# A change to a kernel

A Trainium2 kernel in raw Bass. Each change is traced through the code before it is run; then its result is given, and at the end why.

## The inputs

The reference program's inputs, by name, type and shape:

~~~text
x: float32 [4, 1024, 256]
ctx_1024: float32 [4, 77, 256]
L0_xattn_W: float32 [256, 256]
L0_xattn_b: float32 [256]
L0_ffn_w_router: float32 [256, 8]
L0_ffn_w1: float32 [8, 256, 1024]
L0_ffn_b1: float32 [8, 1024]
L0_ffn_w2: float32 [8, 1024, 256]
L0_ffn_b2: float32 [8, 256]
L1_xattn_Wk: float32 [256, 256]
L1_xattn_Wv: float32 [256, 256]
L1_xattn_bv: float32 [256]
L1_xattn_Wq: float32 [256, 256]
L1_xattn_bq: float32 [256]
L1_xattn_Wo: float32 [256, 256]
L1_xattn_bo: float32 [256]
L1_ffn_w_gate: float32 [1024, 256]
L1_ffn_w_up: float32 [1024, 256]
L1_ffn_w_down: float32 [256, 1024]
~~~

## The kernel

This version passes the check below. Parts that the changes do not touch are left out, as marked.

~~~python
from contextlib import ExitStack
import concourse.bass as bass
from concourse import mybir
ALU = mybir.AluOpType
ACT = mybir.ActivationFunctionType
AX = mybir.AxisListType
F32 = mybir.dt.float32
F16 = mybir.dt.float16
BF16 = mybir.dt.bfloat16
I32 = mybir.dt.int32
U32 = mybir.dt.uint32
P = 128
B, S, D = 4, 1024, 256
M = 77
E, TOP, H = 8, 2, 1024
KD, KH = D // P, H // P
TOK = B * S
ST, TJ = 2, 4
TILES = TOK // P
BLK = 256
NBLK = TOK * TOP // BLK + E - 1
REGION = TOK + BLK
NROW = 3 * KD + E * KH
LN_EPS = 1e-5
Q_EPS = 1e-5
STAGES = 4
MAGIC = 1.5 * 2.0 ** 23
class Order:
    def __init__(self, eng, sem):
        self.eng, self.sem, self.n = eng, sem, 0
    def did(self, instruction):
        self.n += 1
        instruction.then_inc(self.sem, 1)
    def sync(self):
        if self.n:
            self.eng.wait_ge(self.sem, self.n)
    def clear(self):
        self.sync()
        self.eng.sem_clear(self.sem)
        self.n = 0
def build(nc, x, ctx_in, w0, b0, wr, w1, b1, w2, b2, wk, wv, bv, wq, bq, wo, bo, wg, wu, wd, out):
# ... lines 42 to 44 left out
    sent = nc.dram_tensor("sent", (E * REGION, 2 * D), F16, kind="Internal").ap()
    made = nc.dram_tensor("made", (NBLK * BLK, D), F32, kind="Internal").ap()
    with ExitStack() as keep:
        def sb(name, shape, dt, stack=keep):
            return stack.enter_context(nc.sbuf_tensor(name, shape, dt))
        def sem(name):
            return keep.enter_context(nc.semaphore(name))
        def pair(name):
            return [sem(f"{name}{s}") for s in range(ST)]
        def pair_sb(name, shape, dt, stack):
            return [sb(f"{name}{s}", shape, dt, stack) for s in range(ST)]
        ps = keep.enter_context(nc.psum_tensor("ps", [P, 8, 512], F32))
        ident = sb("ident", [P, P], F32)
        ident16 = sb("ident16", [P, P], F16)
        identb = sb("identb", [P, P], BF16)
        ones = sb("ones", [P, P], F32)
        onesb = sb("onesb", [P, P], BF16)
        before = sb("before", [P, P], BF16)
# ... lines 63 to 65 left out
        ctx_sb = sb("ctx_sb", [M, B, D], F32)
        g0 = sb("g0", [P, KD, B * M], F32)
        c0 = sb("c0", [1, B * M], F32)
        g1 = sb("g1", [P, KD, B * M], F32)
        c1 = sb("c1", [1, B * M], F32)
        vo = sb("vo", [M, B, D], F32)
        bcols = sb("bcols", [P, NROW], F32)
        expert = sb("expert", [P, TILES * TOP], F32)
        weight = sb("weight", [P, TILES * TOP], F32)
        rank = sb("rank", [P, TILES * TOP], F32)
        y_slot = sb("y_slot", [P, TILES * TOP], U32)
        prior = sb("prior", [P, TJ + 1, E], BF16)
# ... lines 78 to 83 stand in the diff
        w2h = sb("w2h", [P, E * KH, D], F16, s12)
        w2l = sb("w2l", [P, E * KH, D], F16, s12)
        s0 = ExitStack()
# ... lines 87 to 97 left out
        ctxT = sb("ctxT", [P, KD, B * M], F32, s0)
        eoT = sb("eoT", [P, KD, B * M], F32, s0)
        kpT = sb("kpT", [P, KD, B * M], F32, s0)
        vpT = sb("vpT", [P, KD, B * M], F32, s0)
# ... lines 102 to 109 left out
        stage = [sb(f"stage{n}", [P, 1024], F32, s1) for n in range(STAGES)]
# ... lines 111 to 119 left out
        ex2 = pair_sb("ex2", [P, TJ * TOP], F32, s1)
        hot = pair_sb("hot", [P, TJ * TOP, E], F32, s1)
        picks = pair_sb("picks", [P, TJ, E], BF16, s1)
        pri = pair_sb("pri", [P, TJ, E], BF16, s1)
        prod = pair_sb("prod", [P, TJ * TOP, E], F32, s1)
        rk2 = pair_sb("rk2", [P, TJ * TOP], F32, s1)
# ... lines 126 to 143 stand in the diff
        bxT = sb("bxT", [P, 2 * KD, BLK], F16, s2)
        hid = sb("hid", [P, KH, BLK], F32, s2)
        hidh = sb("hidh", [P, KH, BLK], F16, s2)
        hidl = sb("hidl", [P, KH, BLK], F16, s2)
        by = sb("by", [P, 2, D], F32, s2)
        b2_sb = sb("b2_sb", [P, E, D], F32, s2)
        s2.close()
        s12.close()
        s3 = ExitStack()
        gy = sb("gy", [P, TJ * TOP, D], F32, s3)
# ... lines 154 to 167 stand in the diff
        pr3 = pair_sb("pr3", [P, TJ, M], F32, s3)
        prT3 = pair_sb("prT3", [M, TJ * P], F32, s3)
        stat3 = pair_sb("stat3", [P, TJ, 6], F32, s3)
        mv3 = pair_sb("mv3", [P, TJ, 2], F32, s3)
        nt3 = pair_sb("nt3", [P, 5, TJ], F32, s3)
        nmax3 = pair_sb("nmax3", [P, TJ], F32, s3)
        esum3 = pair_sb("esum3", [P, TJ], F32, s3)
        rinv3 = pair_sb("rinv3", [P, TJ], F32, s3)
        xmax = pair_sb("xmax", [P, TJ], F32, s3)
        xscale = pair_sb("xscale", [P, TJ], F32, s3)
        hfac = pair_sb("hfac", [P, 2, TJ], F32, s3)
        xq = pair_sb("xq", [P, TJ, D], BF16, s3)
        xqT = pair_sb("xqT", [P, KD, TJ * P], BF16, s3)
        relu = [sb(f"relu{n}", [P, H], F32, s3) for n in range(2)]
        hh = pair_sb("hh", [P, H], F32, s3)
        hr = pair_sb("hr", [P, H], F32, s3)
        hq = pair_sb("hq", [P, H], BF16, s3)
        hqT = pair_sb("hqT", [P, KH, P], BF16, s3)
        hm = pair_sb("hm", [P, 5, TJ], F32, s3)
        xo = pair_sb("xo", [P, TJ, D], F32, s3)
        s3.close()
        consts_made, pool_order, vec_order = sem("consts_made"), sem("pool_order"), sem("vec_order")
        ctx_in_sem, weights_in = sem("ctx_loaded"), sem("weights_loaded")
        setup_mm, setup_out, act_order = sem("setup_mm"), sem("setup_out"), sem("act_order")
        stage_full, high_done, low_done = (
            [sem(f"{name}{n}") for n in range(STAGES)] for name in ("stage_full", "high_done", "low_done"))
        x_in, ln1, xT1_mm, xT1, score_mm, score_max, probs = (
            pair(n) for n in ("x_in", "ln1", "xT1_mm", "xT1", "score_mm", "score_max", "probs"))
        probsT_mm, probsT, attn_mm, x1_made, x1_out, ln2 = (
            pair(n) for n in ("probsT_mm", "probsT", "attn_mm", "x1_made", "x1_out", "ln2"))
        xT2_mm, xT2, logit_mm, logit_max, gates, picked, rank_mm, placed, rows_sent = (
            pair(n) for n in ("xT2_mm", "xT2", "logit_mm", "logit_max", "gates", "picked", "rank_mm",
                              "placed", "rows_sent"))
        rows_free, ln1_rstd, ln2_rstd = pair("rows_free"), pair("ln1_rstd"), pair("ln2_rstd")
        zeros_made, count_mm, tables, pads_sent = sem("zeros_made"), sem("count_mm"), sem("tables"), sem("pads_sent")
        y_placed = sem("y_placed")
# ... lines 204 to 210 stand in the diff
        x1_in, x2_made, ln3_guess, ln3_rstd, ln3, xT3_mm, xT3_made, score3_mm, score3_max, probs3 = (
            pair(n) for n in ("x1_in", "x2_made", "ln3_guess", "ln3_rstd", "ln3", "xT3_mm", "xT3_made",
                              "score3_mm", "score3_max", "probs3"))
# ... lines 214 to 216 left out
        gate_mm, up_mm, relu_made, relu2_made, h_made, h_scale, h_round, hq_made, hqT_mm, hqT_made, down_mm = (
            sem(n) for n in ("gate_mm", "up_mm", "relu_made", "relu2_made", "h_made", "h_scale", "h_round", "hq_made",
                             "hqT_mm", "hqT_made", "down_mm"))
        xo_made, out_done = sem("xo_made"), pair("out_done")
        SMALL = 16 * 11
        SENT = 16 * TJ * TOP * B
        def bank_wide(s):
            return ps[:, 4 * s:4 * s + 2, :]
        def bank_c(s):
            return ps[:, 4 * s + 2, :]
        def bank_d(s):
            return ps[:, 4 * s + 3, :]
        def by_tile(ap, width):
            return ap.rearrange("p (j m) -> p j m", j=TJ)[:, :, 0:width]
        gate_ps = ps[:, 0:2, :].rearrange("p a n -> p (a n)")
        up_ps = ps[:, 2:4, :].rearrange("p a n -> p (a n)")
        turned_ps = ps[:, 4, :].bitcast(BF16)
        down_ps = ps[:, 5, 0:D]
        attn_ps = ps[:, 6:8, :]
        def phase1(unit, loop, start=None):
            if start:
                start()
            with loop(0, B - 1) as b:
                unit((b, 0), (b, 1), (b + 1, 0))
                unit((b, 1), (b + 1, 0), (b + 1, 1))
            unit((B - 1, 0), (B - 1, 1), None)
            unit((B - 1, 1), None, None)
        def phase3(unit, loop, start=None):
            if start:
                start()
            def nth(u, b=0):
                return (b + u // ST, u % ST) if not isinstance(b, int) or 0 <= b * ST + u < B * ST else None
# ... lines 249 to 251 left out
            with loop(0, B - 2) as b:
                unit_at(1, b)
                unit_at(2, b)
            for u in range(B * ST - 3, B * ST):
                unit_at(u)
        def tile_no(b, s, j):
            return b * (ST * TJ) + (s * TJ + j)
        def token_rows(rows_ap, b, s):
            return rows_ap[bass.ds(b * S + s * TJ * P, TJ * P), :].rearrange("(j p) d -> p j d", p=P)
        def block_rows(rows_ap, row):
            return rows_ap[bass.ds(row, BLK), :].rearrange("(h p) c -> p h c", p=P)
# ... lines 263 to 266 left out
                return bass.ds(e * KD + half, 1)
            return bass.ds(e * KH + half * (KH // 2), KH // 2)
        def staged(n, which):
# ... lines 270 to 275 stand in the diff
                sp.sem_inc(x1_out[s], 16)
            for n in range(STAGES):
                sp.sem_inc(low_done[n], 1)
# ... lines 279 to 281 left out
            for n, src in enumerate((b0, bq, bv)):
# ... lines 283 to 288 left out
            def load_x(b, s):
                sp.wait_ge(x1_out[s], 16 * b + 16)
                sp.dma_start(xa[s][:], token_rows(x_rows, b, s)).then_inc(x_in[s], 16)
            def load_piece(b, n):
                e_off, which, half = stage_piece(n)
                sp.wait_ge(low_done[n % STAGES], b * (8 // STAGES) + n // STAGES + 1)
# ... lines 295 to 298 left out
                sp.dma_start(staged(n, which), src).then_inc(stage_full[n % STAGES], 16)
            def sp_unit(routing, attention, first):
                b, s = routing
# ... lines 302 to 304 left out
                sp.dma_start(token_rows(x1_rows, b, s), xa[s][:]).then_inc(x1_out[s], 16)
# ... lines 306 to 308 left out
                load_piece(b, 4 * s + 2)
                load_piece(b, 4 * s + 3)
            def sp_start():
# ... lines 312 to 322 stand in the diff
            sp.wait_ge(y_placed, 1)
            def load_block(n):
                row = sp.value_load(block_row[0:1, bass.ds(n, 1)], min_val=0, max_val=E * REGION - BLK)
                sp.dma_start(bx[:], block_rows(sent, row)).then_inc(bx_in, 16)
            load_block(0)
            sp.dma_start(b2_sb[:].rearrange("p e n -> p (e n)"),
                         b2.rearrange("(a e) n -> a (e n)", a=1).to_broadcast([P, E * D])).then_inc(b2_in, 16)
            with sp.Fori(0, NBLK) as n:
                sp.wait_ge(bxT_mm, n + 1)
# ... lines 332 to 351 stand in the diff
            def x1_of(b, s):
                sp.dma_start(xe[s][:], token_rows(x1_rows, b, s)).then_inc(x1_in[s], 16)
            def sp_start():
# ... lines 355 to 363 left out
            outputs(B - 1, ST - 1)
            for s in range(ST):
                sp.wait_ge(out_done[s], 16 * B + 16)
        @block.gpsimd
        def _(pool):
            g = nc.gpsimd
            o = Order(pool, pool_order)
            g.memset(ident[:], 0.0)
            g.memset(before[:], 1.0)
            g.memset(ones[:], 1.0)
            g.memset(onesb[:], 1.0)
            g.memset(magic[:], MAGIC)
            g.memset(prior[:], 0.0)
            o.did(g.iota(iota8[:], [[1, E]], base=0, channel_multiplier=0, allow_small_or_imprecise_dtypes=True))
            o.sync()
            g.affine_select(out=ident[:], in_=ident[:], compare_op=ALU.not_equal, fill=1.0,
                            base=0, pattern=[[-1, P]], channel_multiplier=1)
            o.did(g.affine_select(out=before[:], in_=before[:], compare_op=ALU.is_gt, fill=0.0,
                                  base=0, pattern=[[1, P]], channel_multiplier=-1))
            o.sync()
            g.tensor_copy(ident16[:], ident[:])
# ... lines 385 to 390 stand in the diff
            def low_half(b, n):
                e_off, which, half = stage_piece(n)
                at = weight_at(which, half, b * 2 + e_off)
                hi, lo = ((w1h, w1l), (w2h, w2l))[which]
                pool.wait_ge(high_done[n % STAGES], b * (8 // STAGES) + n // STAGES + 1)
                g.tensor_tensor(lo[:, at, :], staged(n, which), hi[:, at, :], ALU.subtract)\
                 .then_inc(low_done[n % STAGES], 1)
            def send(s, ns):
                for n in ns:
                    g.indirect_dma_start(sent, bass.IndirectOffsetOnAxis(x_slot[s][:, n:n + 1], 0),
                                         rows[s][:, n // TOP, :], None).then_inc(rows_sent[s], 16)
            def pool_unit1(routing, attention, first):
                b, s = routing
# ... lines 404 to 406 left out
                pool.reg_add(turn[s], turn[s], 1)
                send(s, range(0, TJ * TOP // 2))
                low_half(b, 4 * s + 2)
                low_half(b, 4 * s + 3)
                send(s, range(TJ * TOP // 2, TJ * TOP))
# ... lines 412 to 425 stand in the diff
                pool.reg_add(counts[key], counts[key], step)
            for key, step in [("y_in", 16 * TJ * TOP), ("round", 1)] + \
                    [(f"{n}{s}", 16 if n == "x1" else 1) for n in ("x1", "g3", "g4") for s in range(ST)]:
                counts[key] = pool.alloc_register(f"next_{key}")
                pool.reg_mov(counts[key], step)
            def step(instruction):
                o.did(instruction)
                o.sync()
            def newton(b, s, guess, key, done):
                awaited(guess, 1, f"{key}{s}", b, b + 1)
                y, minus_half, t, off = (nt3[s][:, n, :] for n in (1, 2, 3, 4))
                for _ in range(3):
                    step(g.tensor_tensor(t, y, y, ALU.mult))
                    step(g.tensor_tensor(t, t, minus_half, ALU.mult))
                    step(g.tensor_scalar(t, t, 1.5, None, ALU.add))
                    step(g.tensor_tensor(y, y, t, ALU.mult))
                step(g.tensor_tensor(t, y, mv3[s][:, :, 0], ALU.mult))
                g.tensor_scalar(off, t, -1.0, None, ALU.mult).then_inc(done, 1)
            def places(b, s):
                at = bass.ds(b * (ST * TJ * TOP) + s * TJ * TOP, TJ * TOP)
                g.tensor_copy(y_wt[:], weight[:, at])
                step(g.tensor_copy(y_idx[:], y_slot[:, at]))
            def gather(ns):
                for n in ns:
                    g.indirect_dma_start(gy[:, n, :], None, made,
                                         bass.IndirectOffsetOnAxis(y_idx[:, n:n + 1], 0)).then_inc(y_in, 16)
            def weighted(b, s):
                awaited(y_in, 16 * TJ * TOP, "y_in", b, b * ST + s + 1)
                weights = y_wt[:].rearrange("p (n o) -> p n o", o=1).broadcast_to([P, TJ * TOP, D])
                step(g.tensor_tensor(gy[:], gy[:], weights, ALU.mult))
            def summed(b, s):
                both = gy[:].rearrange("p (j k) n -> p j k n", k=TOP)
                step(g.tensor_tensor(both[:, :, 0, :], both[:, :, 0, :], both[:, :, 1, :], ALU.add))
                awaited(x1_in[s], 16, f"x1{s}", b, b + 1)
                g.tensor_tensor(xe[s][:], xe[s][:], both[:, :, 0, :], ALU.add).then_inc(x2_made[s], 1)
# ... lines 461 to 466 stand in the diff
            def pool_unit(b, s, before_, second, first, prep):
                if prep:
                    places(*prep)
                    gather(range(0, TJ * TOP // 2))
                if first:
                    newton(*first, ln3_guess[s], "g3", ln3_rstd[s])
                if prep:
                    gather(range(TJ * TOP // 2, TJ * TOP))
# ... lines 475 to 479 left out
                if first or second:
                    o.clear()
            def pool_start():
                prepared(0, 0)
                newton(0, 0, ln3_guess[0], "g3", ln3_rstd[0])
                o.clear()
# ... lines 486 to 488 left out
                o.clear()
                prepared(1, 0)
                o.clear()
            phase3(pool_unit, pool.Fori, pool_start)
        @block.scalar
        def _(act):
            a = nc.scalar
            BM = B * M
# ... lines 497 to 499 left out
            def two_pieces(bank):
                return ps[:, bank, :].rearrange("p (k n) -> p k n", k=KD)
            act.wait_ge(weights_in, SMALL)
            out_of(1, ctxT[:], ps[:, 0:2, 0:BM])
# ... lines 504 to 521 left out
            a.activation(c0[:], ps[0:1, 6, 0:BM], ACT.Copy).then_inc(setup_out, 1)
            act.wait_ge(setup_mm, 11)
            a.activation(g1[:], ps[:, 2:4, 0:BM], ACT.Copy, scale=scale)
            a.activation(c1[:], ps[0:1, 7, 0:BM], ACT.Copy, scale=scale).then_inc(setup_out, 1)
            for h in range(2):
                out_of(12 + h, vo[:, 2 * h:2 * h + 2, :], ps[0:M, 4 + h, :].rearrange("p (b n) -> p b n", b=2))
            def high_half(b, n):
                e_off, which, half = stage_piece(n)
                at = weight_at(which, half, b * 2 + e_off)
                act.wait_ge(stage_full[n % STAGES], 16 * (b * (8 // STAGES) + n // STAGES) + 16)
                a.activation((w1h, w2h)[which][:, at, :], staged(n, which), ACT.Copy).then_inc(high_done[n % STAGES], 1)
# ... lines 533 to 564 left out
            def act_unit1(routing, attention, first):
                b, s = routing
# ... lines 567 to 581 left out
            def act_start1():
                norm1(0, 0)
                xT1_out(0, 0)
                exps1(0, 0)
# ... lines 586 to 591 stand in the diff
                act.wait_ge(rows_sent[s], SENT)
            with act.Fori(0, NBLK) as n:
                e = act.value_load(block_expert[0:1, bass.ds(n, 1)], min_val=0, max_val=E - 1)
                for c in range(KH):
                    act.wait_ge(hid_mm, KH * n + c + 1)
                    bias = bcols[:, bass.ds(e * KH + (3 * KD + c), 1)]
# ... lines 598 to 609 stand in the diff
            def xT3_out(b, s):
                act.wait_ge(xT3_mm[s], b + 1)
                a.activation(xT3[s][:], attn_ps, ACT.Copy).then_inc(xT3_made[s], 1)
# ... lines 613 to 670 left out
        def _(dve):
# ... lines 672 to 677 left out
            def row_factors(src, stat_, mv_, nt_, done):
# ... lines 679 to 701 left out
                v.scalar_tensor_tensor(off, mv_[:, :, 0], -1.0, y, ALU.mult, ALU.mult).then_inc(done, 1)
            def neg_max(dst, src, done):
                v.tensor_reduce(dst[:], src, AX.X, ALU.max, negate=True).then_inc(done, 1)
            dve.wait_ge(consts_made, 1)
# ... lines 706 to 734 left out
            def picked_experts(b, s):
                dve.wait_ge(gates[s], b + 1)
                o.did(v.reciprocal(rinv[s][:], esum[s][:]))
                o.sync()
                o.did(v.tensor_tensor(pe_[s][:], pe_[s][:], rinv[s][:].unsqueeze(2).to_broadcast([P, TJ, E]),
                                      ALU.mult))
                o.sync()
                for j in range(TJ):
                    last = v.max(top[s][:, j, :], pe_[s][:, j, :])
                o.did(last)
                o.sync()
                for j in range(TJ):
                    last = v.max_index(topi[s][:, j, :], top[s][:, j, :], pe_[s][:, j, :])
                o.did(last)
                o.sync()
                at = bass.ds((b * ST + s) * TJ * TOP, TJ * TOP)
                v.tensor_copy(weight[:, at].rearrange("p (j k) -> p j k", k=TOP), top[s][:, :, 0:TOP])
                o.did(v.tensor_copy(ex2[s][:].rearrange("p (j k) -> p j k", k=TOP), topi[s][:, :, 0:TOP]))
                o.sync()
                v.tensor_copy(expert[:, at], ex2[s][:])
                o.did(v.tensor_tensor(hot[s][:], iota8[:].unsqueeze(1).to_broadcast([P, TJ * TOP, E]),
                                      ex2[s][:].unsqueeze(2).to_broadcast([P, TJ * TOP, E]), ALU.is_equal))
                o.sync()
                pairs = hot[s][:].rearrange("p (j k) e -> p j k e", k=TOP)
                o.did(v.tensor_tensor(picks[s][:], pairs[:, :, 0, :], pairs[:, :, 1, :], ALU.add))
                for j in range(TJ):
                    o.sync()
                    o.did(v.tensor_tensor(prior[:, j + 1, :], prior[:, j, :], picks[s][:, j, :], ALU.add))
                o.sync()
                o.did(v.tensor_copy(pri[s][:], prior[:, 0:TJ, :]))
                o.sync()
                v.tensor_copy(prior[:, 0, :], prior[:, TJ, :]).then_inc(picked[s], 1)
            def places(b, s):
                dve.wait_ge(rank_mm[s], b + 1)
                ranks = bank_c(s)[:, 64:64 + TJ * E].rearrange("p (j e) -> p j e", j=TJ)
                o.did(v.tensor_tensor(prod[s][:].rearrange("p (j k) e -> p j k e", k=TOP),
                                      hot[s][:].rearrange("p (j k) e -> p j k e", k=TOP),
                                      ranks.unsqueeze(2).to_broadcast([P, TJ, TOP, E]), ALU.mult))
                o.sync()
                o.did(v.tensor_reduce(rk2[s][:], prod[s][:], AX.X, ALU.add))
                o.sync()
                at = bass.ds((b * ST + s) * TJ * TOP, TJ * TOP)
                o.did(v.tensor_copy(rank[:, at], rk2[s][:]))
                v.scalar_tensor_tensor(x_slot[s][:], ex2[s][:], float(REGION), rk2[s][:], ALU.mult, ALU.add)\
                 .then_inc(placed[s], 1)
            def dve_unit1(routing, attention, first):
                second_norm(*routing)
                sent_rows(*routing)
                if attention:
                    max1(*attention)
# ... lines 785 to 793 stand in the diff
                first_norm(0, 0)
                first_norm(0, 1)
                max1(0, 0)
                x1(0, 0)
                o.clear()
            phase1(dve_unit1, dve.Fori, dve_start1)
            def step(instruction):
# ... lines 801 to 808 stand in the diff
            step(v.memset(cum[:], 0.0))
            for e in range(E):
                step(v.tensor_tensor(cum[:, e + 1:e + 2], cum[:, e:e + 1], nb[:, e:e + 1], ALU.add))
            step(v.tensor_scalar(bexp[:, 0:1], cum[0:1, E:E + 1], 1.0, None, ALU.subtract))
            step(v.tensor_scalar(bnum[:], bnum[:], bexp[:, 0:1], None, ALU.min))
            NB1 = NBLK + 1
            step(v.tensor_tensor(bcmp[:], cum[0:1, 1:E + 1].unsqueeze(1).to_broadcast([1, NB1, E]),
                                 bnum[:].unsqueeze(2).to_broadcast([1, NB1, E]), ALU.is_le))
            v.tensor_reduce(bexp[:], bcmp[:], AX.X, ALU.add)
            step(v.tensor_tensor(bcnt[:], bcmp[:], nb[0:1, :].unsqueeze(1).to_broadcast([1, NB1, E]), ALU.mult))
            step(v.tensor_reduce(bcum[:], bcnt[:], AX.X, ALU.add))
# ... lines 820 to 826 stand in the diff
            step(v.tensor_tensor(yhot[:], iota8[:].unsqueeze(1).to_broadcast([P, NP_, E]),
                                 expert[:].unsqueeze(2).to_broadcast([P, NP_, E]), ALU.is_equal))
            step(v.tensor_tensor(yhot[:], yhot[:], cum[:, 0:E].unsqueeze(1).to_broadcast([P, NP_, E]), ALU.mult))
# ... lines 830 to 835 stand in the diff
                 .then_inc(bxT_made, 1)
            transposed_block(0)
            dve.wait_ge(b2_in, 16)
            o.clear()
            with dve.Fori(0, NBLK) as n:
                e = dve.value_load(block_expert[0:1, bass.ds(n, 1)], min_val=0, max_val=E - 1)
                for c in range(0, KH, 2):
                    dve.wait_ge(hid_made, KH * n + c + 2)
                    o.did(v.tensor_copy(hidh[:, c:c + 2, :], hid[:, c:c + 2, :]))
                    o.sync()
                    v.tensor_tensor(hidl[:, c:c + 2, :], hid[:, c:c + 2, :], hidh[:, c:c + 2, :], ALU.subtract)\
# ... lines 847 to 849 left out
                for h in range(2):
                    dve.wait_ge(by_mm, 2 * n + h + 1)
                    v.tensor_tensor(by[:, h, :], ps[:, 4 + h, 0:D],
                                    b2_sb[:, bass.ds(e, 1), :].rearrange("p a n -> p (a n)"), ALU.add)\
# ... lines 854 to 867 stand in the diff
                    if n < 2:
                        last = v.tensor_copy((wgT, wuT)[n][:, k, :], src)
                    else:
# ... lines 871 to 876 stand in the diff
                step(last)
                for j in range(TJ):
                    last = v.bn_aggr(mv3[s][:, j, :], stat3[s][:, j, :])
                step(last)
                ve, y, minus_half, t = (nt3[s][:, n, :] for n in range(4))
                step(v.tensor_scalar(ve, mv3[s][:, :, 1], LN_EPS, None, ALU.add))
                v.tensor_scalar(minus_half, ve, -0.5, None, ALU.mult)
                step(v.tensor_scalar(t.bitcast(I32), ve.bitcast(I32), 1, None, ALU.logical_shift_right))
                v.tensor_scalar(y.bitcast(I32), t.bitcast(I32), -1.0, float(0x5F3759DF), ALU.mult, ALU.add)\
                 .then_inc(done[s], 1)
            def ln3_stats(b, s):
                dve.wait_ge(x2_made[s], b + 1)
                stats(xe[s], s, ln3_guess)
# ... lines 890 to 892 left out
            def x3(b, s):
                dve.wait_ge(probs3[s], b + 1)
                o.did(v.reciprocal(rinv3[s][:], esum3[s][:]))
# ... lines 896 to 898 left out
                for j in range(TJ):
                    last = v.scalar_tensor_tensor(xc[s][:, j, :], out4[:, j, :], rinv3[s][:, j:j + 1],
                                                  xe[s][:, j, :], ALU.mult, ALU.add)
# ... lines 902 to 905 left out
            def row_scales(b, s):
                dve.wait_ge(ln4[s], b + 1)
                step(v.tensor_reduce(xmax[s][:], xn3[s][:], AX.X, ALU.max, apply_absolute_value=True))
                step(v.tensor_scalar(xmax[s][:], xmax[s][:], Q_EPS, None, ALU.max))
                step(v.reciprocal(xscale[s][:], xmax[s][:]))
                step(v.tensor_scalar(xscale[s][:], xscale[s][:], 127.0, None, ALU.mult))
                for j in range(TJ):
                    last = v.tensor_scalar(xn3[s][:, j, :], xn3[s][:, j, :], xscale[s][:, j:j + 1], MAGIC,
                                           ALU.mult, ALU.add)
                o.did(last)
            def row_integers(b, s):
                o.sync()
                v.tensor_scalar(xq[s][:], xn3[s][:], MAGIC, None, ALU.subtract).then_inc(xq_made[s], 1)
# ... lines 919 to 922 left out
            def x4(b, s, j):
                dve.wait_ge(down_mm, tile_no(b, s, j) + 1)
                v.scalar_tensor_tensor(xo[s][:, j, :], down_ps, hm[s][:, 4, j:j + 1], xc[s][:, j, :],
                                       ALU.mult, ALU.add).then_inc(xo_made, 1)
            def dve_unit(b, s, before_, second, first, prep):
                for j in range(TJ):
# ... lines 929 to 936 left out
                    v.tensor_tensor(hh[j % 2][:], relu[j % 2][:], up_ps, ALU.mult).then_inc(h_made, 1)
# ... lines 938 to 940 left out
                    step(v.tensor_scalar(lim, top_, hfac[s][:, 0, j:j + 1], Q_EPS, ALU.mult, ALU.max))
                    step(v.reciprocal(inv, lim))
                    v.tensor_scalar(fac, inv, 127.0, hfac[s][:, 0, j:j + 1], ALU.mult, ALU.mult).then_inc(h_scale, 1)
                    o.did(v.tensor_scalar(back, lim, 1.0 / 127.0, wmean[:, 2:3], ALU.mult, ALU.mult))
# ... lines 945 to 955 left out
                    v.tensor_scalar(hq[j % 2][:], hr[j % 2][:], MAGIC, None, ALU.subtract).then_inc(hq_made, 1)
                    if j == 1 and second:
                        ln4_stats(*second)
                    if j == 2 and second:
                        row_scales(*second)
# ... lines 961 to 966 stand in the diff
                ln4_stats(0, 0)
                ln3_stats(0, 1)
                row_scales(0, 0)
                row_integers(0, 0)
                max3(0, 1)
                o.clear()
            phase3(dve_unit, dve.Fori, dve_start)
            x4(B - 1, ST - 1, TJ - 1)
        @block.tensor
        def _(pe):
            BM = B * M
            for s in range(ST):
                pe.sem_inc(placed[s], 1)
            pe.sem_inc(by_made, 1)
            def mm(out_, lhsT, rhs, first, last):
                return nc.tensor.matmul(out_, lhsT, rhs, start=first, stop=last)
            def tr(out_, in_, identity):
                return nc.tensor.matmul(out_, in_, identity, start=True, stop=True, is_transpose=True)
            pe.wait_ge(consts_made, 1)
            pe.wait_ge(ctx_in_sem, 16)
            for k in range(KD):
                for b in range(B):
                    last = tr(ps[:, k, b * M:(b + 1) * M], ctx_sb[:, b, k * P:(k + 1) * P], ident[0:M, 0:M])
            last.then_inc(setup_mm, 1)
            pe.wait_ge(weights_in, SMALL)
            tr(ps[:, 6, 0:NROW], bcols_in[:], ident[0:NROW, 0:NROW]).then_inc(setup_mm, 1)
            for n, w in enumerate((w0_sb, wk_sb, wv_sb, wo_sb)):
                for k in range(KD):
                    for c in range(KD):
                        last = tr(ps[:, 2 + n, k * D + c * P:k * D + (c + 1) * P], w[:, c, k * P:(k + 1) * P], ident[:])
                last.then_inc(setup_mm, 1)
            def product(bank, w, rhs):
                for m in range(KD):
                    for k in range(KD):
                        last = mm(ps[:, bank + m, 0:BM], w[:, k, m * P:(m + 1) * P], rhs[:, k, :], k == 0, k == KD - 1)
# ... lines 1002 to 1027 left out
            def scores(bank, b, xT_, g_, c_):
                at = bass.ds(b * M, M)
# ... lines 1030 to 1060 left out
            def logits(b, s):
                pe.wait_ge(xT2[s], b + 1)
                for j in range(TJ):
                    for k in range(KD):
                        last = mm(bank_c(s)[:, j * E:(j + 1) * E], xT[s][:, k, j * P:(j + 1) * P], wr_sb[:, k, :],
                                  k == 0, k == KD - 1)
                last.then_inc(logit_mm[s], 1)
            def ranks(b, s):
                pe.wait_ge(picked[s], b + 1)
                dst = bank_c(s)[:, 64:64 + TJ * E]
                mm(dst, before[:], picks[s][:].rearrange("p j e -> p (j e)"), True, False)
                mm(dst, onesb[:], pri[s][:].rearrange("p j e -> p (j e)"), False, True).then_inc(rank_mm[s], 1)
            def pe_unit1(routing, attention, first):
# ... lines 1074 to 1076 left out
                turn2(*routing)
                if attention:
                    turn_probs1(*attention)
                logits(*routing)
                if attention:
                    attend1(*attention)
                ranks(*routing)
            def pe_start1():
                turn1(0, 0)
                scores1(0, 0)
                turn_probs1(0, 0)
                attend1(0, 0)
            phase1(pe_unit1, pe.Fori, pe_start1)
# ... lines 1090 to 1095 stand in the diff
            def transpose_block(n):
                pe.wait_ge(bx_in, 16 * n + 16)
                bank = ps[:, 6, :].bitcast(F16).rearrange("p (c n) -> p c n", c=2 * KD)
                for h in range(2):
                    for c in range(2 * KD):
                        last = tr(bank[:, c, h * P:(h + 1) * P], bx[:, h, c * P:(c + 1) * P], ident16[:])
                last.then_inc(bxT_mm, 1)
            transpose_block(0)
            with pe.Fori(0, NBLK) as n:
                e = pe.value_load(block_expert[0:1, bass.ds(n, 1)], min_val=0, max_val=E - 1)
                pe.wait_ge(bxT_made, n + 1)
                for c in range(KH):
                    if c >= 4:
                        pe.wait_ge(hid_made, KH * n + c - 3)
                    dst = ps[:, c % 4, 0:BLK]
                    cols = slice(c * P, (c + 1) * P)
                    for k in range(KD):
                        hi = w1h[:, bass.ds(e * KD + k, 1), cols].rearrange("p a n -> p (a n)")
                        lo = w1l[:, bass.ds(e * KD + k, 1), cols].rearrange("p a n -> p (a n)")
                        mm(dst, hi, bxT[:, k, :], k == 0, False)
                        mm(dst, hi, bxT[:, KD + k, :], False, False)
                        last = mm(dst, lo, bxT[:, k, :], False, k == KD - 1)
                    last.then_inc(hid_mm, 1)
                transpose_block(n + 1)
                pe.wait_ge(by_made, 2 * n + 1)
                for h in range(2):
                    dst = ps[:, 4 + h, 0:D]
                    rows_ = slice(h * P, (h + 1) * P)
                    for c in range(KH):
                        if h == 0 and c % 2 == 0:
                            pe.wait_ge(hid_split, KH // 2 * n + c // 2 + 1)
                        hi = w2h[:, bass.ds(e * KH + c, 1), :].rearrange("p a n -> p (a n)")
                        lo = w2l[:, bass.ds(e * KH + c, 1), :].rearrange("p a n -> p (a n)")
                        mm(dst, hidh[:, c, rows_], hi, c == 0, False)
# ... lines 1130 to 1150 stand in the diff
                pe.wait_ge(ln3[s], b + 1)
                transposed_tiles(s, xn3[s], ident[:], attn_ps).then_inc(xT3_mm[s], 1)
            def scores3(b, s):
# ... lines 1154 to 1161 left out
            def turn_integers(b, s):
                pe.wait_ge(xq_made[s], b + 1)
                transposed_tiles(s, xq[s], identb[:], turned_ps.rearrange("p (k n) -> p k n", k=KD))\
                    .then_inc(xqT_mm[s], 1)
            def turn_hidden(t, j):
                pe.wait_ge(hq_made, t + 1)
                for c in range(KH):
                    last = tr(turned_ps[:, c * P:(c + 1) * P], hq[j % 2][:, c * P:(c + 1) * P], identb[:])
                last.then_inc(hqT_mm, 1)
            def down(t, j):
# ... lines 1172 to 1174 left out
                for c in range(KH):
                    last = mm(down_ps, hqT[j % 2][:, c, :], wdT[:, c, :], c == 0, c == KH - 1)
                last.then_inc(down_mm, 1)
            def widened(dst, w, s, j):
                for half in range(2):
                    n = slice(half * 512, half * 512 + 512)
                    for k in range(KD):
                        last = mm(dst[:, n], xqT[s][:, k, j * P:(j + 1) * P], w[:, k, n], k == 0, k == KD - 1)
# ... lines 1183 to 1247 left out
~~~

## The check

Each version is built for the chip and then run in the instruction-level simulator with its race detector on. The run must end, and the outputs must be finite and agree with the reference within bounds. A version can fail by a data race, a semaphore race, a deadlock, NaN or inf, wrong values, a read of memory that it has not written, or a refusal by the build. The simulator fills memory that was never written with NaN and refuses most reads of bytes that still belong to an earlier tile.

## Change 1, to the kernel above

~~~diff
--- before.py
+++ after.py
@@ -78,6 +78,11 @@
         block_expert = sb("block_expert", [1, NBLK + 1], I32)
         block_row = sb("block_row", [1, NBLK + 1], I32)
         pad_row = sb("pad_row", [1, E], I32)
+        bnum = sb("bnum", [1, NBLK + 1], F32)
+        prow = sb("prow", [1, E], F32)
+        tsum = sb("tsum", [P, 3], F32)
+        tscale = sb("tscale", [P, 3], F32)
+        wmean = sb("wmean", [P, 3], F32)
         s12 = ExitStack()
         w1h = sb("w1h", [P, E * KD, H], F16, s12)
         w1l = sb("w1l", [P, E * KD, H], F16, s12)
@@ -126,18 +131,20 @@
         x_slot = pair_sb("x_slot", [P, TJ * TOP], U32, s1)
         zrow = sb("zrow", [P, 2, 2 * D], F16, s1)
         s1.close()
+        tern = [sb(f"tern{n}", [P, H // P * D], F32, s12) for n in range(3)]
+        ternq = [sb("ternq", [P, H // P * D], BF16, s12)[:]]
+        ternq += [tern[0][:].bitcast(BF16)[:, n * H // P * D:(n + 1) * H // P * D] for n in range(2)]
         st = ExitStack()
+        sb("still_sent", [P, 12 * 1024], mybir.dt.uint8, st)
         cnt = sb("cnt", [P, E], F32, st)
         nb = sb("nb", [P, E], F32, st)
         cum = sb("cum", [P, E + 1], F32, st)
         yhot = sb("yhot", [P, TILES * TOP, E], F32, st)
         ybase = sb("ybase", [P, TILES * TOP], F32, st)
-        bnum = sb("bnum", [1, NBLK + 1], F32, st)
         bcmp = sb("bcmp", [1, NBLK + 1, E], F32, st)
         bcnt = sb("bcnt", [1, NBLK + 1, E], F32, st)
         bexp = sb("bexp", [1, NBLK + 1], F32, st)
         bcum = sb("bcum", [1, NBLK + 1], F32, st)
-        prow = sb("prow", [1, E], F32, st)
         st.close()
         s2 = ExitStack()
         bx = sb("bx", [P, 2, 2 * D], F16, s2)
@@ -154,14 +161,9 @@
         y_idx = sb("y_idx", [P, TJ * TOP], U32, s3)
         y_wt = sb("y_wt", [P, TJ * TOP], F32, s3)
         xe = pair_sb("xe", [P, TJ, D], F32, s3)
-        tern = [sb(f"tern{n}", [P, H // P * D], F32, s3) for n in range(2)]
-        ternq = [sb(f"ternq{n}", [P, H // P * D], BF16, s3) for n in range(2)]
         wgT = sb("wgT", [P, KD, H], BF16, s3)
         wuT = sb("wuT", [P, KD, H], BF16, s3)
         wdT = sb("wdT", [P, KH, D], BF16, s3)
-        tsum = sb("tsum", [P, 3], F32, s3)
-        tscale = sb("tscale", [P, 3], F32, s3)
-        wmean = sb("wmean", [P, 3], F32, s3)
         xc = pair_sb("xc", [P, TJ, D], F32, s3)
         xn3 = pair_sb("xn3", [P, TJ, D], F32, s3)
         xT3 = pair_sb("xT3", [P, KD, TJ * P], F32, s3)
@@ -204,7 +206,8 @@
         bx_in, bxT_mm, bxT_made = sem("bx_in"), sem("bxT_mm"), sem("bxT_made")
         hid_mm, hid_made, hid_split = sem("hid_mm"), sem("hid_made"), sem("hid_split")
         b2_in, by_mm, by_made, by_out = sem("b2_in"), sem("by_mm"), sem("by_made"), sem("by_out")
-        tern_in = [sem(f"tern_in{n}") for n in range(2)]
+        tern_in = [sem(f"tern_in{n}") for n in range(3)]
+        pads_placed, tern_scaled = sem("pads_placed"), sem("tern_scaled")
         tern_sum, tern_total, tern_quant, tern_T, tern_out = (
             sem(n) for n in ("tern_sum", "tern_total", "tern_quant", "tern_T", "tern_out"))
         y_in, pool_order3 = sem("y_in"), sem("pool_order3")
@@ -270,6 +273,12 @@
             k = 1 if which == 0 else KH // 2
             return stage[n % STAGES][:].rearrange("p (k c) -> p k c", k=k)
         block = keep.enter_context(nc.Block())
+        def pads(eng, experts):
+            eng.wait_ge(zeros_made, 1)
+            eng.wait_ge(pads_placed, 1)
+            for e in experts:
+                row = eng.value_load(pad_row[0:1, e:e + 1], min_val=0, max_val=E * REGION - BLK)
+                eng.dma_start(block_rows(sent, row), zrow[:]).then_inc(pads_sent, 16)
         @block.sync
         def _(sp):
             for s in range(ST):
@@ -312,11 +321,14 @@
                 for s in range(ST):
                     load_x(0, s)
             phase1(sp_unit, sp.Fori, sp_start)
-            sp.wait_ge(zeros_made, 1)
-            sp.wait_ge(tables, 1)
-            for e in range(E):
-                row = sp.value_load(pad_row[0:1, e:e + 1], min_val=0, max_val=E * REGION - BLK)
-                sp.dma_start(block_rows(sent, row), zrow[:]).then_inc(pads_sent, 16)
+            for s in range(ST):
+                sp.wait_ge(x1_out[s], 16 * B + 16)
+                sp.wait_ge(picked[s], B)
+            for n, w in enumerate((wg, wu, wd)):
+                c = H // P if n < 2 else KD
+                sp.dma_start(tern[n][:].rearrange("p (c n) -> p c n", c=c), w.rearrange("(c p) n -> p c n", p=P))\
+                  .then_inc(tern_in[n], 16)
+            pads(sp, range(0, E // 2))
             for s in range(ST):
                 sp.wait_ge(rows_sent[s], SENT)
             sp.wait_ge(pads_sent, 16 * E)
@@ -332,20 +344,9 @@
                 load_block(n + 1)
                 sp.wait_ge(by_made, 2 * n + 3)
                 sp.dma_start(block_rows(made, n * BLK), by[:]).then_inc(by_out, 16)
-            for s in range(ST):
-                sp.wait_ge(x1_out[s], 16 * B + 16)
             sp.wait_ge(by_out, 16 * NBLK + 16)
-            tern_src = [w.rearrange("(c p) n -> p c n", p=P) for w in (wg, wu, wd)]
-            def load_ternary(n):
-                c = H // P if n < 2 else KD
-                sp.dma_start(tern[n % 2][:].rearrange("p (c n) -> p c n", c=c), tern_src[n])\
-                  .then_inc(tern_in[n % 2], 16)
-            load_ternary(0)
-            load_ternary(1)
             for s in range(ST):
                 sp.dma_start(xe[s][:], token_rows(x1_rows, 0, s)).then_inc(x1_in[s], 16)
-            sp.wait_ge(tern_quant, 1)
-            load_ternary(2)
             def outputs(b, s):
                 sp.wait_ge(xo_made, tile_no(b, s, TJ - 1) + 1)
                 sp.dma_start(token_rows(out_rows, b, s), xo[s][:]).then_inc(out_done[s], 16)
@@ -385,6 +386,9 @@
             g.tensor_copy(identb[:], ident[:]).then_inc(consts_made, 1)
             pool.wait_ge(setup_out, 13)
             g.memset(zrow[:], 0.0).then_inc(zeros_made, 1)
+            g.iota(bnum[:], [[1, NBLK + 1]], base=0, channel_multiplier=0, allow_small_or_imprecise_dtypes=True)
+            g.iota(prow[:], [[REGION, E]], base=0, channel_multiplier=0, allow_small_or_imprecise_dtypes=True)\
+             .then_inc(consts_made, 1)
             turn = [pool.alloc_register(f"turn{s}") for s in range(ST)]
             for s in range(ST):
                 pool.reg_mov(turn[s], 2)
@@ -412,14 +416,18 @@
                 pool.wait_ge(rows_sent[s], 16 * TJ * TOP * b + 16 * TJ * TOP)
                 pool.sem_inc(rows_free[s], 1)
             phase1(pool_unit1, pool.Fori)
-            for s in range(ST):
-                pool.wait_ge(rows_sent[s], SENT)
-                pool.wait_ge(x1_out[s], 16 * B + 16)
-            g.iota(bnum[:], [[1, NBLK + 1]], base=0, channel_multiplier=0, allow_small_or_imprecise_dtypes=True)
-            g.iota(prow[:], [[REGION, E]], base=0, channel_multiplier=0, allow_small_or_imprecise_dtypes=True)\
-             .then_inc(consts_made, 1)
+            o = Order(pool, pool_order3)
+            pool.wait_ge(tern_scaled, 1)
+            for n in range(3):
+                w = tern[n][:]
+                o.did(g.tensor_scalar(w, w, tscale[:, n:n + 1], MAGIC, ALU.mult, ALU.add))
+                o.sync()
+                o.did(g.tensor_scalar(w, w, MAGIC - 1.0, MAGIC + 1.0, ALU.max, ALU.min))
+                o.sync()
+                g.tensor_scalar(ternq[n], w, MAGIC, None, ALU.subtract).then_inc(tern_quant, 1)
+                pool.wait_ge(tern_quant, n + 1)
+            o.clear()
             pool.wait_ge(by_out, 16 * NBLK + 16)
-            o = Order(pool, pool_order3)
             counts = {}
             def awaited(signal, step, key, b, nth):
                 pool.wait_ge(signal, step * nth if isinstance(b, int) else counts[key])
@@ -461,6 +469,11 @@
             def prepared(b, s):
                 places(b, s)
                 gather(range(TJ * TOP))
+                if (b, s) == (0, 0):
+                    pool.wait_ge(x2_made[s], 1)
+                    pool.reg_add(counts["y_in"], counts["y_in"], 16 * TJ * TOP)
+                    pool.reg_add(counts["x10"], counts["x10"], 16)
+                    return
                 weighted(b, s)
                 summed(b, s)
                 pool.wait_ge(x2_made[s], b + 1)
@@ -586,6 +599,12 @@
                 probsT_out(0, 0)
                 norm1(0, 1)
             phase1(act_unit1, act.Fori, act_start1)
+            for n in range(3):
+                act.wait_ge(tern_in[n], 16)
+                if n:
+                    act.wait_ge(tern_sum, n)
+                a.activation(ternq[0], tern[n][:], ACT.Abs, accum_out=tsum[:, n:n + 1]).then_inc(tern_sum, 1)
+            pads(act, range(E // 2, E))
             act.wait_ge(y_placed, 1)
             act.wait_ge(tables, 1)
             for s in range(ST):
@@ -598,12 +617,6 @@
                     act.wait_ge(tables, 1)
                     a.activation(hid[:, c, :], ps[:, c % 4, 0:BLK], ACT.Gelu_apprx_tanh, bias=bias)\
                      .then_inc(hid_made, 1)
-            for n in range(3):
-                act.wait_ge(tern_in[n % 2], 16 * (n // 2 + 1))
-                if n == 2:
-                    act.wait_ge(tern_T, 1)
-                a.activation(ternq[n % 2][:], tern[n % 2][:], ACT.Abs, accum_out=tsum[:, n:n + 1])\
-                 .then_inc(tern_sum, 1)
             def normalised(b, s, rstd, done):
                 act.wait_ge(rstd[s], b + 1)
                 scaled_rows(xn3[s], (xe if rstd is ln3_rstd else xc)[s], nt3[s], done[s])
@@ -785,9 +798,9 @@
                 if first:
                     first_norm(*first)
                 gate_max(*routing)
+                picked_experts(*routing)
                 if attention:
                     x1(*attention)
-                picked_experts(*routing)
                 places(*routing)
                 o.clear()
             def dve_start1():
@@ -801,8 +814,11 @@
                 o.did(instruction)
                 o.sync()
             dve.wait_ge(consts_made, 2)
+            for n in range(2):
+                dve.wait_ge(low_done[n], 8 // STAGES * B + 1)
             dve.wait_ge(count_mm, 1)
             step(v.tensor_copy(cnt[:], ps[:, 0, 0:E]))
+            v.tensor_tensor(pad_row[:], prow[:], cnt[0:1, :], ALU.add).then_inc(pads_placed, 1)
             step(v.tensor_scalar(nb[:], cnt[:], 1.0 / BLK, 0.5 - 0.5 / BLK, ALU.mult, ALU.add))
             step(v.tensor_scalar(nb[:], nb[:], MAGIC, None, ALU.add))
             step(v.tensor_scalar(nb[:], nb[:], MAGIC, None, ALU.subtract))
@@ -820,7 +836,6 @@
             v.tensor_copy(block_expert[:], bexp[:])
             step(v.tensor_tensor(bnum[:], bnum[:], bcum[:], ALU.subtract))
             step(v.tensor_scalar(bnum[:], bnum[:], float(BLK), None, ALU.mult))
-            v.tensor_tensor(pad_row[:], prow[:], cnt[0:1, :], ALU.add)
             v.scalar_tensor_tensor(block_row[:], bexp[:], float(REGION), bnum[:], ALU.mult, ALU.add)\
              .then_inc(tables, 1)
             NP_ = TILES * TOP
@@ -830,6 +845,9 @@
             step(v.tensor_reduce(ybase[:], yhot[:], AX.X, ALU.add))
             v.scalar_tensor_tensor(y_slot[:], ybase[:], float(BLK), rank[:], ALU.mult, ALU.add).then_inc(y_placed, 1)
             dve.wait_ge(y_placed, 1)
+            dve.wait_ge(tern_total, 1)
+            step(v.tensor_scalar(wmean[:], ps[:, 7, 0:3], 1.0 / (D * H), Q_EPS, ALU.mult, ALU.max))
+            v.reciprocal(tscale[:], wmean[:]).then_inc(tern_scaled, 1)
             def transposed_block(n):
                 dve.wait_ge(bxT_mm, n + 1)
                 v.tensor_copy(bxT[:], ps[:, 6, :].bitcast(F16).rearrange("p (c n) -> p c n", c=2 * KD))\
@@ -854,14 +872,6 @@
                      .then_inc(by_made, 1)
                 o.clear()
             for n in range(3):
-                dve.wait_ge(tern_total, n + 1)
-                c = slice(n, n + 1)
-                step(v.tensor_scalar(wmean[:, c], ps[:, 7, 0:1], 1.0 / (D * H), Q_EPS, ALU.mult, ALU.max))
-                step(v.reciprocal(tscale[:, c], wmean[:, c]))
-                w = tern[n % 2][:]
-                step(v.tensor_scalar(w, w, tscale[:, c], MAGIC, ALU.mult, ALU.add))
-                step(v.tensor_scalar(w, w, MAGIC - 1.0, MAGIC + 1.0, ALU.max, ALU.min))
-                v.tensor_scalar(ternq[n % 2][:], w, MAGIC, None, ALU.subtract).then_inc(tern_quant, 1)
                 dve.wait_ge(tern_T, n + 1)
                 for k in range(KD):
                     src = ps[:, 5 + k, :].bitcast(BF16)
@@ -871,6 +881,17 @@
                         last = v.tensor_copy(wdT[:, :, k * P:(k + 1) * P], src.rearrange("p (c n) -> p c n", c=KH))
                 last.then_inc(tern_out, 1)
             o.clear()
+            def first_sum():
+                dve.wait_ge(y_in, 16 * TJ * TOP)
+                dve.wait_ge(x1_in[0], 16)
+                for k in range(TOP):
+                    for j in range(TJ):
+                        n = j * TOP + k
+                        last = v.scalar_tensor_tensor(xe[0][:, j, :], gy[:, n, :], y_wt[:, n:n + 1],
+                                                      xe[0][:, j, :], ALU.mult, ALU.add)
+                    if k < TOP - 1:
+                        step(last)
+                last.then_inc(x2_made[0], 1)
             def stats(src, s, done):
                 for j in range(TJ):
                     last = v.bn_stats(stat3[s][:, j, :], src[:, j, :])
@@ -961,6 +982,7 @@
                 o.sync()
                 o.clear()
             def dve_start():
+                first_sum()
                 ln3_stats(0, 0)
                 max3(0, 0)
                 x3(0, 0)
@@ -1090,6 +1112,8 @@
             for s in range(ST):
                 pe.wait_ge(placed[s], B + 1)
             mm(ps[:, 0, 0:E], onesb[:], prior[:, 0, :], True, True).then_inc(count_mm, 1)
+            pe.wait_ge(tern_sum, 3)
+            mm(ps[:, 7, 0:3], ones[:], tsum[:], True, True).then_inc(tern_total, 1)
             pe.wait_ge(tables, 1)
             for n in range(STAGES):
                 pe.wait_ge(low_done[n], 8 // STAGES * B + 1)
@@ -1130,21 +1154,16 @@
                         mm(dst, hidh[:, c, rows_], lo, False, False)
                         last = mm(dst, hidl[:, c, rows_], hi, False, c == KH - 1)
                     last.then_inc(by_mm, 1)
+            pe.wait_ge(by_made, 2 * NBLK + 1)
+            pe.wait_ge(bxT_made, NBLK + 1)
             for n in range(3):
-                pe.wait_ge(tern_sum, n + 1)
-                if n:
-                    pe.wait_ge(tern_quant, n)
-                else:
-                    pe.wait_ge(by_made, 2 * NBLK + 1)
-                    pe.wait_ge(bxT_made, NBLK + 1)
-                mm(ps[:, 7, 0:1], ones[:], tsum[:, n:n + 1], True, True).then_inc(tern_total, 1)
                 pe.wait_ge(tern_quant, n + 1)
                 if n:
                     pe.wait_ge(tern_out, n)
                 for k in range(KD):
                     for c in range(KH):
                         at = c * D + k * P if n < 2 else k * H + c * P
-                        last = tr(ps[:, 5 + k, :].bitcast(BF16)[:, c * P:(c + 1) * P], ternq[n % 2][:, at:at + P], identb[:])
+                        last = tr(ps[:, 5 + k, :].bitcast(BF16)[:, c * P:(c + 1) * P], ternq[n][:, at:at + P], identb[:])
                 last.then_inc(tern_T, 1)
             pe.wait_ge(tern_out, 3)
             def turn3(b, s):
~~~

### Trace

1. Inventory, in diff order.
- SBUF: `bnum`, `prow`, `tsum`, `tscale`, `wmean` move to `keep`. Three `tern` and one `ternq` join `s12`, and `ternq[1..2]` become BF16 views of `tern[0]`. The 12 KiB `still_sent` precedes the `st` tables.
- Semaphores: third `tern_in`, `pads_placed`, `tern_scaled`.
- `pads` is split over sp (e 0..3) and act (e 4..7).
- sp: ternary loads move ahead of the pads, and the late loads go.
- pool: early iotas. The `rows_sent`/`x1_out` waits go, and quantisation arrives. `prepared(0,0)` waits for `x2_made`.
- act: Abs sums before the blocks.
- dve: `picked_experts` before `x1`; `low_done` waits; early `pad_row`; `wmean` for three columns; `first_sum`.
- pe: one sum matmul into bank 7, and transposes without the per-weight sums.

2. Placement after `s1.close()`. Each `tern` is 2048*4 = 8192 B and `ternq` is 4096 B, so 28672 B from the start of `s1`. `s2` then adds 2048 (bx) + 2048 + 8192 + 4096 + 4096 + 2048 + 8192 = 30720, ending at 59392. The declarations between `s0` and `stage` are left out. `stage` alone is 16384. `zrow` (2048) and the small pairs follow it.

3. Does it fit? Printed `keep` is about 19.7 KB: constants 2048, ctx_sb 4096, g0/g1 4928, c0/c1 2464, vo 4096, bcols 280, the four routing arrays 1024, then prior, tables and new names about 600, plus three hidden lines. The weights are 4*32768 = 131072. With 59392 that is near 210.2 KB against about 208 KiB. The slack with `s2` open is about 2.7 KB if the hidden lines hold only small constants. The growth in `keep` itself is 160+32+36 B. The exact total cannot be formed, and nothing printed exceeds the limit.

4. Is `s3` clear of `tern`, now that `tern` must outlive the blocks? `s3` starts at `w1h`. gy 8, xe 8, wgT/wuT/wdT 12, xc 8, xn3 8, xT3 8, pr3/prT3 6.4, xq/xqT 8, relu/hh/hr 24, hq/hqT 8, xo 8: about 107 KiB, under the 128 KiB before `tern`. Disjoint.

5. Ternary loads overwrite the front of `s1`. sp waits `x1_out[s] >= 80` and `picked[s] >= 4`. `x1_out` starts at 16 and gains 16 four times, so 80 is the last write-out. `picked` rises in `picked_experts` after `gates`, thus after logits and after `sent_rows` on the same dve. Rows may still be in flight to `sent`; they need to sit in bytes 28672..40960, which `still_sent` leaves alone. The rows' declaration is hidden, but the padding is consistent with it.

6. `st` tables start at 40960 and hold roughly 32+32+36+2048+256+1280+1280+160+160, some 5.3 KB. dve now waits `low_done[0]` and `[1]` for 9. Each stage gets 2 pieces per b, 8 in all, plus sp's initial 1: 9 is the last. This covers stages 0 and 1. Nothing of `rows` is touched as far as can be seen.

7. `b2_sb` now lies at 51200..59392, so it may cover stages 2 and 3 and `zrow`. `zrow`: sp waits `pads_sent >= 128`, the total of both queues, so no partial mix can satisfy it. Stages 2/3: is the last `low_half` read over? sp waits `rows_sent[1] >= SENT`. In `pool_unit1`, `low_half(b, 4*s+3)` stands before `send(s, range(4, 8))`. The Pool queue is FIFO, but a consecutive Pool instruction is no barrier between Q7 cores, by the Trainium skill's GPSIMD page. The ordering is through issue plus DMA completion, not `low_done[3]`. sp's own waits on `low_done[3]` reach only 8. This is the weakest link and stays open.

8. `bx`, `hid`, `hidh`, `hidl`, `by`: bx follows sp's waits; every other write descends from `bx_in` through `bxT_mm`, `bxT_made`, `hid_mm`. pe also waits all four `low_done`. Closed.

9. Pads. `pad_row = prow + cnt` comes after the stepped copy of `cnt`, with `prow` ready by `consts_made` 2. The second increment follows `setup_out >= 13` on pool, behind the first on the same engine, so wait 1 and wait 2 stay unambiguous. Pads are no longer after `rows_sent`: do they collide with sends? Sends use ranks below cnt[e]; pads use rows e*4352+cnt .. +256, at most e*4352+4352. Disjoint bytes, and the two halves by expert also are disjoint. Reads of `sent` wait for both.

10. Sums. act waits `tern_in[n] >= 16` and, for n = 1 and 2, `tern_sum >= n` before rewriting scratch `ternq[0]`. pe waits `tern_sum >= 3`, multiplies `ones` by `tsum[:, 0:3]` into bank 7. The latest earlier bank 7 users are phase 1, finished by `placed` B+1 and act's own order. dve reads bank 7 after `tern_total`; pe meanwhile uses bank 6 and, after `bxT_made`, 0..5. `wmean` is stepped before `reciprocal`.

11. Pool quantisation. n=0: in place on `tern[0]`, output to separate `ternq[0]`, then wait `tern_quant >= 1`. n=1 writes bytes 0..4095 of `tern[0]`, reads `tern[1]`. n=2 writes bytes 4096..8191. The slices are 0:2048 and 2048:4096 of 4096 BF16. The wait `tern_quant >= n+1` orders the first overwrite after `tern[0]` was read. All operands are SBUF, legal for this engine.

12. pe transposes wait `by_made >= 79` and `bxT_made >= 40` once, then `tern_quant >= n+1` and `tern_out >= n`. Banks 5 and 6 are released between weights.

13. Deadlock? sp pads need `pads_placed`, from dve, from `count_mm` and pool's `low_done`; none needs a pad. dve waits `tern_total`, from pe, from act sums, from sp loads issued before sp's pads. pool waits `tern_scaled`, from dve. No cycle. `picked_experts` before `x1`: `gates` needs pe logits; pe `ranks` comes after `attend1`, so `x1` still gets its input. The hidden act order shows no printed conflict.

14. `first_sum`: `y_in >= 128` implies all eight gathers, issued after `places` stepped `y_wt`. k=0 updates four j slices, step, then k=1; n = j*TOP+k matches `(j k)`. pool holds at `x2_made[0] >= 1` before further gathers and adds 128 and 16 to the two counters, as `awaited` would have. x1 + w0*g0 + w1*g1 is the same sum.

15. Weighing. No certain fault appears. The riskiest new access is the `b2_sb` load over stages 2/3, closed by `sp.wait_ge(rows_sent[s], SENT)` only through Pool's order; next come the hidden `s1` layout and the SBUF total. The forecast is a pass, with a data race as the main alternative.

Verdict before the run: it passes the check (chance of passing: 76 in 100).

### Result

The version failed with a data race.

~~~text
RaceCondition: Single-core race (core 0)
WRITE(b2_sb) without proper synchronization with prior op READ(stage2) which is Pool instruction #110, but this WRITE is only synchronized with Pool instructions through #105. The current op is SDMA packets on HWDGE queue of SP (qSPDynamicHW) engines 0,1,2,3,4,5,6,7,8,9,10,11,12,13,14,15 (#68 on engine 0).
Prior Instruction I-623 :  PL TensorTensor wait:S[high_done2]>=8 out=[dt.float16@w2l_set+14336:[[16384, 128], [1, 1024]]] in=[dt.float32@stage2_set:[[1024, 128], [1, 1024]], dt.float16@w2h_set+14336:[[16384, 128], [1, 1024]]] op=AluOpType.subtract  update:S[low_done2]++1
Current Instruction I-271 :  SP DMACopy out=[dt.float32@b2_sb_set:[[2048, 128], [1, 2048]]] in=[dt.float32@in_L0_ffn_b2_set:[[0, 128], [1, 2048]]] queue=qSPDynamicHW mode=Copy oob_is_err=True cce_op=AluOpType.bypass single_packet=False ant_dge_precooked=True  update:S[b2_in]+=16
~~~

## Trying a fix

Step 7 left this open. Pool #110 is its last `low_half` read of `stage2`; SP's waits certify Pool only through #105, so the `b2_sb` load may overwrite it. The early iotas removed the later `consts_made` ordering. SP needs `low_done` at 9, covering `stage3` too.

~~~diff
--- before.py
+++ after.py
@@ -334,4 +334,6 @@
             sp.wait_ge(pads_sent, 16 * E)
             sp.wait_ge(y_placed, 1)
+            for n in range(STAGES):
+                sp.wait_ge(low_done[n], 8 // STAGES * B + 1)
             def load_block(n):
                 row = sp.value_load(block_row[0:1, bass.ds(n, 1)], min_val=0, max_val=E * REGION - BLK)
~~~

Each `low_done` starts with one increment and gains two per batch element, so 9 counts its last read. PE already waits for that value, and Pool reaches it without needing anything SP issues afterwards, so no deadlock follows. No space or semaphore is added. The remaining risk is a second fault behind this one, in the unseen `s1` layout or in the new `first_sum` handover; a pass is likelier. Chance of passing: 83 in 100.

The patched version passed the check.

The run confirms that SP's wait for all four `low_done` counts closes the reported race, and no second fault showed; the version was not run on a chip. It cures the fault. It also holds `load_block(0)` back, though only the `b2_sb` load needs the order, and repeats stages 0 and 1, which dve already covers. Widening dve's `for n in range(2)` would serve through `y_placed`, untested.

## Why change 1 failed

Where the last readers of its bytes are compute instructions of another engine, a new writer has to wait, directly or through other waits, for a completion that covers them: the readers' own count, or the count of a later compute instruction or of an explicit drain on the same engine. The change puts `tern` and `ternq` in front of `s2`, which moves `b2_sb` 28672 bytes further from the start of `s1`, onto bytes of `stage2`, and it also takes away the order that covered those reads. Before the change, Pool's second `consts_made` increment came after phase 1, so dve's wait for it, and `y_placed` after it, covered the last `low_half`. On a chip, the Trainium skill's GPSIMD page says a Pool instruction does not wait for other cores' shares of the previous one.

The trace in hindsight. Step 7 reached the exact place: "The ordering is through issue plus DMA completion, not `low_done[3]`", and left it open. Step 15 then called the load "closed by `sp.wait_ge(rows_sent[s], SENT)` only through Pool's order", although step 7 had cited the page that denies this. The same gap holds for stage 2.

Step 9 checked the moved iotas only for the values of `consts_made` and did not ask what their old position ordered. The added dve loop `for n in range(2)` replaced that order for stages 0 and 1 only. Step 8's remark that pe waits all four `low_done` is true but does not protect `b2_sb`, since its load does not depend on those waits.

Step 15 did rank this load as the riskiest access, but the gap from step 7 was the fault, and the forecast should have been the data race.

To carry over. When a change moves a Pool instruction whose semaphore came after the last reads of a buffer, or places another tensor over that buffer, list what that semaphore ordered. Require each new writer over those bytes to descend from the completion of the last reads, by their own increments or by that of a later compute instruction or an explicit drain on the same engine; the completion of a DMA that Pool issued later, without first waiting for those reads or draining, does not stand for them.
